# A change to a kernel

A Trainium2 kernel in Tile. Each change is traced through the code before it is run; then its result is given, and at the end why.

## The inputs

From the reference program:

~~~python
kernel_name = 'mk_xattn_seq_d4_seqx_r4_3a6ed1'
~~~

The reference program's inputs, by name, type and shape:

~~~text
x: float32 [4, 1024, 288]
ctx_1152: float32 [4, 64, 288]
mask_BxSxS2_ff0: float32 [4, 1024, 64]
L0_xattn_ln1_g: float32 [288]
L0_xattn_ln1_b: float32 [288]
L0_xattn_wq1: float32 [288, 288]
L0_xattn_bq1: float32 [288]
L0_xattn_wk1: float32 [288, 288]
L0_xattn_bk1: float32 [288]
L0_xattn_wv1: float32 [288, 288]
L0_xattn_bv1: float32 [288]
L0_xattn_wo1: float32 [288, 288]
L0_xattn_bo1: float32 [288]
L0_xattn_ln2_g: float32 [288]
L0_xattn_ln2_b: float32 [288]
L0_xattn_wq2: float32 [288, 288]
L0_xattn_bq2: float32 [288]
L0_xattn_wk2: float32 [288, 288]
L0_xattn_bk2: float32 [288]
L0_xattn_wv2: float32 [288, 288]
L0_xattn_bv2: float32 [288]
L0_xattn_wo2: float32 [288, 288]
L0_xattn_bo2: float32 [288]
L0_xattn_ln3_g: float32 [288]
L0_xattn_ln3_b: float32 [288]
L0_xattn_wfc1: float32 [1152, 288]
L0_xattn_bfc1: float32 [1152]
L0_xattn_wfc2: float32 [288, 1152]
L0_xattn_bfc2: float32 [288]
L1_xattn_Wq: float32 [288, 288]
L1_xattn_Wk: float32 [288, 288]
L1_xattn_Wv: float32 [288, 288]
L1_xattn_Wo: float32 [288, 288]
L1_xattn_Wk_vip: float32 [288, 288]
L1_xattn_Wv_vip: float32 [288, 288]
L1_xattn_Wo_vip: float32 [288, 288]
L2_xattn_ln1_g: float32 [288]
L2_xattn_ln1_b: float32 [288]
L2_xattn_Wq1: float32 [288, 288]
L2_xattn_Wk1: float32 [288, 288]
L2_xattn_Wv1: float32 [288, 288]
L2_xattn_Wo1: float32 [288, 288]
L2_xattn_bo1: float32 [288]
L2_xattn_ln2_g: float32 [288]
L2_xattn_ln2_b: float32 [288]
L2_xattn_Wq2: float32 [288, 288]
L2_xattn_Wk2: float32 [288, 288]
L2_xattn_Wv2: float32 [288, 288]
L2_xattn_Wo2: float32 [288, 288]
L2_xattn_bo2: float32 [288]
L2_xattn_ln3_g: float32 [288]
L2_xattn_ln3_b: float32 [288]
L2_xattn_Wff1: float32 [288, 2304]
L2_xattn_bff1: float32 [2304]
L2_xattn_Wff2: float32 [1152, 288]
L2_xattn_bff2: float32 [288]
L3_xattn_ln1_g: float32 [288]
L3_xattn_ln1_b: float32 [288]
L3_xattn_wq1: float32 [288, 288]
L3_xattn_bq1: float32 [288]
L3_xattn_wk1: float32 [288, 288]
L3_xattn_bk1: float32 [288]
L3_xattn_wv1: float32 [288, 288]
L3_xattn_bv1: float32 [288]
L3_xattn_wo1: float32 [288, 288]
L3_xattn_bo1: float32 [288]
L3_xattn_ln2_g: float32 [288]
L3_xattn_ln2_b: float32 [288]
L3_xattn_wq2: float32 [288, 288]
L3_xattn_bq2: float32 [288]
L3_xattn_wk2: float32 [288, 288]
L3_xattn_bk2: float32 [288]
L3_xattn_wv2: float32 [288, 288]
L3_xattn_bv2: float32 [288]
L3_xattn_wo2: float32 [288, 288]
L3_xattn_bo2: float32 [288]
L3_xattn_ln3_g: float32 [288]
L3_xattn_ln3_b: float32 [288]
L3_xattn_wfc1: float32 [1152, 288]
L3_xattn_bfc1: float32 [1152]
L3_xattn_wfc2: float32 [288, 1152]
L3_xattn_bfc2: float32 [288]
~~~

## The kernel

This version passes the check below. Parts that the changes do not touch are left out, as marked.

~~~python
import math
from contextlib import ExitStack, contextmanager, nullcontext
import concourse.bass as bass
import concourse.tile as tile
from concourse import mybir, bass_isa
from concourse.masks import make_identity
from concourse._compat import with_exitstack
F32 = mybir.dt.float32
BF16 = mybir.dt.bfloat16
I32 = mybir.dt.int32
AF = mybir.ActivationFunctionType
ALU = mybir.AluOpType
AX = mybir.AxisListType
PSUM = bass.MemoryType.PSUM
P = 128
B, S, C, H, D, T, FF = 4, 1024, 288, 16, 18, 64, 1152
NTB = S // P
NT = B * NTB
CK, NC3 = 96, 3
HP = 32
NG = 4
N_VIP = T - 4
MAGIC = 12582912.0
# ... lines 24 to 29 stand in the diff
        self.tc, self.nc = tc, tc.nc
        nc = self.nc
        self.cp = ctx.enter_context(tc.tile_pool(name="const", bufs=1))
        self.wk = None
        self.sm = ctx.enter_context(tc.tile_pool(name="small", bufs=4))
        self.idf = self.cp.tile([P, P], F32, name="idf")
# ... lines 36 to 49 left out
    def work(self, name, bufs=2):
# ... lines 51 to 53 left out
        self.wk = outer
    def ps2(self):
        return self.pa.tile([P, 2, 512], F32, tag="A", name="ps2")
    def ps1(self, dt=F32):
        return self.pb.tile([P, 512 if dt == F32 else 1024], dt, tag="B", name="ps1")
    def tmp(self, n, tag, dt=F32):
        return self.wk.tile([P, n], dt, tag=tag, name=tag)
# ... lines 61 to 89 left out
    def ln_apply(self, b, j, stats, g, beta):
        nc = self.nc
        mv, rstd = stats
# ... lines 93 to 118 left out
        sc = self.stat([P, 1], "sc")
# ... lines 120 to 143 left out
            "T": pool.tile([width, n_in // width, n_out + 1], BF16, name=f"{name}T"),
# ... lines 145 to 150 left out
    def quant_weight(self, pool, w, wd, bias, col0=0):
# ... lines 152 to 156 left out
        wn = pool.tile([CK, oc, n_in], F32, tag=f"wn{oc}", name="wn")
        nc.sync.dma_start(wn, wd.rearrange("(c p) i -> p c i", p=CK))
        mx = self.sm.tile([CK, oc], F32, tag="wmx", name="wmx")
        mn = self.sm.tile([CK, oc], F32, tag="wmn", name="wmn")
        nc.vector.tensor_reduce(mx, wn, AX.X, ALU.max)
        nc.vector.tensor_reduce(mn, wn, AX.X, ALU.min)
# ... lines 163 to 171 left out
        for c in range(oc):
            t = self.wk.tile([CK, n_in], F32, tag=f"wt{n_in}", name="wt")
            nc.vector.tensor_scalar(t, wn[:, c, :], rsw[:, c : c + 1], MAGIC, ALU.mult, ALU.add)
# ... lines 175 to 228 left out
        ps = self.ps1()
# ... lines 230 to 233 left out
    def row_tile(self, ap, i):
        return ap[i * HP : (i + 1) * HP]
    def scores_qk(self, qT, kT, g, qt, i):
        ps = self.ps2()
# ... lines 238 to 246 left out
    def exp_step(self, pool, qT, kT, v, acc, g, qh, kt, scale, rounded):
        nc = self.nc
        for pr in range(2):
            ps = self.ps2()
            for j in range(2):
                i = 2 * pr + j
# ... lines 253 to 265 left out
            for j in range(2):
                i = 2 * pr + j
                nc.tensor.matmul(
                    acc[i * HP : (i + 1) * HP, :],
# ... lines 270 to 278 left out
        ps = self.ps1()
# ... lines 280 to 284 left out
    def pad_tile(self, pool, name, one=False):
        t = pool.tile([P, H, HP], F32, name=name)
# ... lines 287 to 301 left out
    def ctx_keys_T(self, kbd, pairs, bias=None):
        nc = self.nc
        nc.gpsimd.memset(kbd, 0.0)
        for g in range(NG):
# ... lines 306 to 316 left out
            for i in range(4):
                rows = slice(i * HP, (i + 1) * HP)
# ... lines 319 to 331 left out
        ps = self.ps2()
# ... lines 333 to 368 left out
    def per_head(self, ap, n):
        return ap.unsqueeze(2).to_broadcast([P, H, n])
# ... lines 371 to 374 left out
    def quant_self(self, L, w):
        tc, nc = self.tc, self.nc
        with tc.tile_pool(name=f"{L}aw", bufs=1) as wp, tc.tile_pool(name=f"{L}at", bufs=1) as at:
# ... lines 378 to 380 left out
            wo = self.qweight(wp, C, C, CK, "wo")
            with tc.tile_pool(name=f"{L}an", bufs=2) as np_, self.work(f"{L}anw"):
                for n, k in enumerate("qkv"):
                    self.quant_weight(np_, wqkv, w[f"w{k}1"], w[f"b{k}1"], n * C)
                self.quant_weight(np_, wo, w["wo1"], w["bo1"])
            with tc.tile_pool(name=f"{L}ep", bufs=3) as ep, self.work(f"{L}ak"):
                qpad = at.tile([P, NTB, H, HP], F32, name="qpad")
                nc.gpsimd.memset(qpad, 0.0)
                kpads = [self.pad_tile(at, f"kpad{n}", one=True) for n in range(2)]
                v = at.tile([P, NTB, H, HP], F32, name="v")
                nc.gpsimd.memset(v, 0.0)
                nc.gpsimd.memset(v[:, :, :, D : D + 1], 1.0)
                for b in range(B):
                    self.quant_self_attn(b, at, ep, w, g1, b1, wqkv, wo, qpad, kpads, v)
    def quant_ctx(self, L, w, ctxT, mask):
        tc, nc = self.tc, self.nc
        with ExitStack() as es:
            wp = es.enter_context(tc.tile_pool(name=f"{L}cw", bufs=1))
            ct = es.enter_context(tc.tile_pool(name=f"{L}ct", bufs=1))
            g2 = self.load_bc(wp, w["ln2_g"], C, "g2")
            b2 = self.load_bc(wp, w["ln2_b"], C, "b2")
            wq = self.qweight(wp, C, C, CK, "wq2")
            wo = self.qweight(wp, C, C, CK, "wo2")
            msk = ct.tile([P, NT, T], F32, name="msk")
            for b in range(B):
                nc.sync.dma_start(
                    msk[:, b * NTB : (b + 1) * NTB, :], mask[b].rearrange("(t p) k -> p t k", p=P)
# ... lines 408 to 411 left out
            with tc.tile_pool(name=f"{L}cn", bufs=2) as np_, self.work(f"{L}cnw"):
                self.quant_weight(np_, wq, w["wq2"], w["bq2"])
                self.quant_weight(np_, wo, w["wo2"], w["bo2"])
# ... lines 415 to 418 left out
                wv2 = self.load_w(np_, w["wv2"], C, "wv2")
# ... lines 420 to 429 left out
            for b in range(B):
                stats = self.ln_stats(b, 1e-5)
# ... lines 432 to 470 left out
    def quant_ff(self, L, w, out):
        tc, nc = self.tc, self.nc
        x = self.x
        with ExitStack() as es:
            wp = es.enter_context(tc.tile_pool(name=f"{L}fw", bufs=1))
            g3 = self.load_bc(wp, w["ln3_g"], C, "g3")
# ... lines 477 to 483 left out
            for b in range(B):
                stats = self.ln_stats(b, 1e-5)
                for j in range(NTB):
# ... lines 487 to 490 left out
                    qs = self.stat([P, 1], "qs")
# ... lines 492 to 507 left out
    def quant_self_attn(self, b, at, ep, w, g1, b1, wqkv, wo, qpad, kpads, v):
# ... lines 509 to 513 left out
        stats = self.ln_stats(b, 1e-6)
# ... lines 515 to 573 left out
    def vip_block(self, w, ctxT):
# ... lines 575 to 580 left out
        ):
# ... lines 582 to 590 left out
            with tc.tile_pool(name="vn", bufs=1) as np_:
# ... lines 592 to 604 left out
                for n, k in enumerate(("Wv", "Wv_vip")):
                    wv = self.load_w(np_, w[k], C, k)
# ... lines 607 to 717 left out
    def linear_residual(self, a, w, bias, t):
        nc = self.nc
        aT = self.wk.tile([CK, NC3, P], F32, tag="aT", name="aT")
        self.transpose_f32(aT, a, CK, NC3)
        ps = self.ps1()
# ... lines 723 to 730 left out
    def fq_self_attn(self, w):
        tc, nc = self.tc, self.nc
        with ExitStack() as es:
# ... lines 734 to 736 left out
            wo = self.load_w(gp, w["Wo1"], C, "wo")
# ... lines 738 to 741 left out
            with tc.tile_pool(name="f1w", bufs=1) as wp, tc.tile_pool(name="f1n", bufs=2) as np_:
# ... lines 743 to 745 left out
                for b in range(B):
                    stats = self.ln_stats(b, 1e-5)
# ... lines 748 to 750 left out
                        hT = self.wk.tile([CK, NC3, P], F32, tag="aT", name="aT")
# ... lines 752 to 763 left out
            sums = gp.tile([P, NT, H], F32, name="sums")
# ... lines 765 to 827 left out
            for b in range(B):
# ... lines 829 to 848 left out
                for j in range(NTB):
                    nc.vector.tensor_scalar(a[:, j, :], a[:, j, :], pv, None, ALU.mult)
                    self.linear_residual(a[:, j, :], wo, bo, b * NTB + j)
    def fq_ctx_attn(self, w, ctxT):
        tc, nc = self.tc, self.nc
        with ExitStack() as es:
# ... lines 855 to 857 left out
            wo = self.load_w(gp, w["Wo2"], C, "wo")
# ... lines 859 to 866 left out
            with tc.tile_pool(name="f2n", bufs=1) as np_:
                ctx = self.load_ctx(np_, ctxT)
                wkv = self.load_w(np_, w["Wkv2"], 2 * C, "wkv")
                kv = np_.tile([P, B, 2 * C], F32, name="kv")
                kmx = np_.tile([P, B, 2], F32, name="kmx")
                knm = np_.tile([P, B, 2], F32, name="knm")
                for b in range(B):
# ... lines 874 to 877 left out
                    y = kv[:, b, :].rearrange("p (m n) -> p m n", m=2)
# ... lines 879 to 882 left out
                for b in range(B):
                    yk, yv = kv[:, b, :C], kv[:, b, C:]
# ... lines 885 to 891 left out
                    for i in range(4):
                        rows = slice(i * HP, (i + 1) * HP)
# ... lines 894 to 900 left out
            with tc.tile_pool(name="f2w", bufs=1) as wp:
                g2 = self.load_bc(wp, w["ln2_g"], C, "g2")
                b2 = self.load_bc(wp, w["ln2_b"], C, "b2")
                wq = self.load_w(wp, w["Wq2"], C, "wq")
                for b in range(B):
                    stats = self.ln_stats(b, 1e-5)
                    for j in range(NTB):
                        t = b * NTB + j
                        h = self.ln_apply(b, j, stats, g2, b2)
                        hT = self.wk.tile([CK, NC3, P], F32, tag="aT", name="aT")
# ... lines 911 to 914 left out
                        self.min_max(mx[:, t, :], nmn[:, t, :], qn[:, t, :].unsqueeze(1))
            q = self.global_params(gp, mx, nmn, "qq")
            qstep = gp.tile([P, 1], F32, name="qstep")
            nc.vector.tensor_scalar(qstep, q["d"], SCALE, None, ALU.mult)
            nm = gp.tile([P, NT, H], F32, name="nm")
            sums = gp.tile([P, NT, H], F32, name="sums")
# ... lines 921 to 945 left out
            for t in range(NT):
# ... lines 947 to 949 left out
                nc.gpsimd.tensor_copy(qp[:, :, D : D + 1], nm[:, t, :].unsqueeze(2))
# ... lines 951 to 966 left out
                self.linear_residual(a, wo, bo, t)
    def fq_ff(self, w):
# ... lines 969 to 975 left out
        ):
            g3 = self.load_bc(wp, w["ln3_g"], C, "g3")
# ... lines 978 to 983 left out
            for b in range(B):
                stats = self.ln_stats(b, 1e-5)
                for hf in range(2):
                    hT = ft.tile([CK, NC3, 512], F32, tag="hT", name="hT")
                    for j in range(4):
                        h = self.ln_apply(b, hf * 4 + j, stats, g3, b3)
# ... lines 990 to 1009 left out
                    for j in range(4):
                        t = b * NTB + hf * 4 + j
# ... lines 1012 to 1017 left out
        self.tc, self.nc, self.wk = net.tc, net.nc, None
        for k in ("cp", "sm", "idf", "idb", "ones", "x"):
            setattr(self, k, getattr(net, k))
class Fast(Net):
# ... lines 1022 to 1044 left out
    def watch_range(self, lo, hi, t, name):
        nc = self.nc
        p = t.shape[0]
        ext = self.sm.tile([p, 2], F32, tag="ext", name=name)
        nc.vector.tensor_reduce(ext[:, 0:1], t, AX.X, ALU.max)
        nc.vector.tensor_reduce(ext[:, 1:2], t, AX.X, ALU.min)
        nc.vector.tensor_scalar(ext[:, 0:1], ext[:, 0:1], hi, None, ALU.is_gt)
        nc.vector.tensor_scalar(ext[:, 1:2], ext[:, 1:2], lo, None, ALU.is_lt)
        n = self.n_bad
        self.n_bad += 1
        nc.vector.tensor_tensor(self.bad[:p, n : n + 1], ext[:, 0:1], ext[:, 1:2], ALU.max)
    @staticmethod
    def weave(gens, width, every):
        gens, active, rounds = list(gens), [], 0
        while gens or active:
            if gens and len(active) < width and (rounds % every == 0 or not active):
                active.append(gens.pop(0))
            rounds += 1
            for g in list(active):
                if next(g, gens) is gens:
                    active.remove(g)
    def run_stages(self, stages):
        state = [{"next": 0, "busy": 0, "done": set()} for _ in stages]
        active, mode = [], None
# ... lines 1069 to 1079 left out
        def begin():
            for st, sg in zip(state, stages):
                while (
                    st["busy"] < sg[1]
                    and st["next"] < len(sg[0])
                    and sg[2](st["next"], [x["done"] for x in state])
                ):
                    n = st["next"]
                    t = free["p"]
                    active.append(
                        {"st": st, "sg": sg, "n": n, "at": t, "end": None, "kind": None}
                    )
                    st["next"] += 1
# ... lines 1093 to 1095 left out
        while active:
            now = free["p"]
            ready = [a for a in active if a["at"] <= now]
# ... lines 1099 to 1101 left out
            late = [a for a in ready if a["kind"] not in (None, SIDE, mode)]
            same = [a for a in ready if a not in late]
            if late and (not same or now - min(a["at"] for a in late) > 6.0):
                a = min(late, key=lambda a: a["at"])
                mode = a["kind"]
                free["a"] = max(free["a"], now) + 1.3
            else:
                a = min(same, key=lambda a: (a["kind"] not in (SIDE, GELU), stages.index(a["sg"])))
# ... lines 1110 to 1124 left out
        assert all(len(st["done"]) == len(sg[0]) for st, sg in zip(state, stages))
# ... lines 1126 to 1133 left out
        sc = self.sm.tile([P, m], F32, tag=f"sc{tag}", name="sc", bufs=6)
# ... lines 1135 to 1150 left out
        per, most = (min(m, 2), kc) if kc == NC3 else (1, 5)
# ... lines 1152 to 1174 left out
    def norm_stats_of(self, t0, m, eps):
        try:
            at = self.norm_stats_slow(t0, m, eps)
            while True:
                next(at)
# ... lines 1180 to 1207 left out
    def norm_dve(self, h, t, stats, j, g, beta):
        nc = self.nc
        rstd, nmr = stats
        nc.vector.tensor_scalar(
            h, self.x[:, t, :], rstd[:, j : j + 1], nmr[:, j : j + 1], ALU.mult, ALU.add
        )
        nc.vector.tensor_tensor(h, h, g, ALU.mult)
        nc.vector.tensor_tensor(h, h, beta, ALU.add)
    def norm_apply(self, h, t, stats, g, beta, t0=None):
        nc = self.nc
        rstd, nmr = stats
        j = t % NTB if t0 is None else t - t0
        nc.scalar.activation(
            h, self.x[:, t, :], AF.Identity, bias=nmr[:, j : j + 1], scale=rstd[:, j : j + 1]
        )
        nc.gpsimd.tensor_tensor(h, h, g, ALU.mult)
        nc.gpsimd.tensor_tensor(h, h, beta, ALU.add)
    def round_levels(self, h, tag):
        nc = self.nc
        _, m, n = h.shape
        sc = self.sm.tile([P, m], F32, tag=f"sc{tag}", name="sc", bufs=10)
        nc.vector.tensor_reduce(sc, h, AX.X, ALU.max, apply_absolute_value=True)
# ... lines 1230 to 1236 stand in the diff
            nc.vector.tensor_scalar(q[:, j, :], t, MAGIC, None, ALU.subtract)
        return q, sc
    def turn_levels(self, q, width, qT):
        nc = self.nc
        _, m, n = q.shape
        kc = n // width
        ps = self.ps1(BF16)
        for j in range(m):
            for c in range(kc):
                k = j * kc + c
                nc.tensor.transpose(
                    ps[:width, k * P : (k + 1) * P], q[:, j, c * width : (c + 1) * width], self.idb
                )
        nc.scalar.copy(
            qT.rearrange("p c (a t) -> p a c t", a=m),
            ps[:width, : m * kc * P].rearrange("p (a c t) -> p a c t", a=m, c=kc),
        )
    def level_weight(self, pool, np_, parts, n_in, width, name, p=CK, spread=True):
# ... lines 1255 to 1257 left out
        w = {"T": pool.tile([width, kc, n_out], BF16, name=f"{name}T")}
# ... lines 1259 to 1262 left out
        for wd, bias in parts:
# ... lines 1264 to 1267 left out
            wn = np_.tile([p, oc, n_in], F32, tag=f"wn{oc}", name="wn")
            nc.sync.dma_start(wn, wd.rearrange("(c p) i -> p c i", p=p))
            mx = self.sm.tile([p, oc], F32, tag="wmx", name="wmx")
            mn = self.sm.tile([p, oc], F32, tag="wmn", name="wmn")
            nc.vector.tensor_reduce(mx, wn, AX.X, ALU.max)
            nc.vector.tensor_reduce(mn, wn, AX.X, ALU.min)
# ... lines 1274 to 1287 left out
            self.watch_range(-256.0, 1.0, lo, "wext")
            for c in range(oc):
                t = self.wk.tile([p, n_in], F32, tag=f"wt{n_in}", name="wt")
                nc.vector.tensor_scalar(t, wn[:, c, :], rsw[:, c : c + 1], MAGIC, ALU.mult, ALU.add)
# ... lines 1292 to 1330 left out
    def level_pieces(self, np_, wd, n_in, width, p, put, sw, bias=None):
# ... lines 1332 to 1335 left out
        per = max(1, 1152 // n_in)
# ... lines 1337 to 1340 left out
            terms = np_.tile([p, 4, N_TERMS], BF16, name="wterms")
        src = wd.rearrange("(c p) i -> p c i", p=p)
        def load(c0):
            m = min(per, oc - c0)
            wn = np_.tile([P, 1152], F32, tag="wn", name="wn", bufs=3)
            wn = wn[:p, : m * n_in].rearrange("p (c i) -> p c i", c=m)
# ... lines 1347 to 1353 stand in the diff
            if c0 + 2 * per < oc:
                loaded.append(load(c0 + 2 * per))
            st = self.sm.tile([P, 6, 4], F32, tag="wps", name="wps", bufs=2)
            mx, mn, rsw, lo, hi = (st[:p, k, :m] for k in range(5))
            s = sw[:, c0 : c0 + m]
            nc.vector.tensor_reduce(mx, wn, AX.X, ALU.max)
            nc.vector.tensor_reduce(mn, wn, AX.X, ALU.min)
# ... lines 1361 to 1367 left out
            self.watch_range(-256.0, 1.0, lo, "wext")
# ... lines 1369 to 1376 left out
            ahead = None
            for n in range(len(runs) + 1):
                now = ahead
                if n < len(runs):
                    c, k0 = runs[n]
                    t = wn[:, c, k0 * width : min((k0 + run) * width, n_in)]
# ... lines 1383 to 1393 left out
                    ahead = (q, c, k0)
                if now:
                    q, c, k0 = now
# ... lines 1397 to 1414 left out
    def three_parts(self, d, outs):
        nc = self.nc
        for k, o in enumerate(outs):
            nc.gpsimd.tensor_copy(o, d.unsqueeze(2).to_broadcast(list(o.shape)))
            if k < 2:
                nc.gpsimd.tensor_tensor(d, d, o[:, :, 0], ALU.subtract)
    def ctx_aside(self, w, ctxT, mask, cw, np_):
        nc = self.nc
        small = np_.tile([P, 2 * NG + 3], F32, name="csm")
        bq, bk, swo = small[:, :NG], small[:, NG : 2 * NG], small[:CK, 2 * NG :]
        nc.sync.dma_start(bq, w["bq2p"])
# ... lines 1426 to 1439 stand in the diff
            wq["sw"],
        )
        yield from self.level_pieces(
            np_, w["wo2"], C, CK, CK, lambda c: (wo["T"][:, :, c * CK : (c + 1) * CK], False), swo
# ... lines 1444 to 1460 stand in the diff
                    ps[:, : B * T].rearrange("p (b k) -> p b k", b=B),
                    lhsT=wk[:, k, :],
                    rhs=ctx[:, k, :, 0, :],
                    start=(k == 0),
                    stop=(k == NC3 - 1),
                )
            for i in range(4):
                rows = slice(i * HP, (i + 1) * HP)
                nc.vector.tensor_scalar(
                    kg[rows, :, i % 2 * T : (i % 2 + 1) * T],
                    ps[rows, : B * T].rearrange("p (b k) -> p b k", b=B),
# ... lines 1472 to 1501 stand in the diff
                rows = slice(r * T, (r + 1) * T)
                v = lambda ap: ap[rows].rearrange("p (j r d) -> p j r d", r=2, d=D)[:, :, r]
                nc.vector.tensor_tensor(vb[rows, :, r, :D], v(ps[:, :C]), v(bv), ALU.add)
                nc.vector.memset(vb[rows, :, r, D : D + 1], 1.0)
            nc.sync.dma_start(cw["vbd"][:, b], vb)
# ... lines 1507 to 1523 left out
        at = 0
# ... lines 1525 to 1538 left out
    def level_residual(self, qT, sc, w, t, j, bias=None):
        nc = self.nc
        ps = self.ps1()
        self.mm(ps[:, :C], qT[:, :, j * P : (j + 1) * P], w["T"], 0, C)
        y = self.wk.tile([P, C], F32, tag="y", name="y", bufs=2)
        nc.vector.scalar_tensor_tensor(y, ps[:, :C], sc[:, j : j + 1], w["sw"], ALU.mult, ALU.mult)
        if bias is not None:
            nc.vector.tensor_tensor(y, y, bias, ALU.add)
        nc.gpsimd.tensor_tensor(self.x[:, t, :], self.x[:, t, :], y, ALU.add)
# ... lines 1548 to 1557 left out
    def quant_self(self, L, w, beside, ready, early):
        tc, nc = self.tc, self.nc
        with ExitStack() as es:
# ... lines 1561 to 1564 left out
            if ready is not None:
                wqk = []
                for k in "qk":
                    m = {"T": wp.tile([CK, NC3, NG * P], BF16, name=f"w{k}1T")}
# ... lines 1569 to 1573 left out
                    wqk.append(m)
                wv, wo = (
# ... lines 1576 to 1578 left out
            else:
                with self.psum8(f"{L}w"), tc.tile_pool(name=f"{L}an", bufs=2) as np_, self.work(f"{L}anw"):
                    wqk = []
                    for k in "qk":
# ... lines 1583 to 1587 left out
                        wqk.append(m)
                    wv = self.level_weight(wp, np_, [(w["wv1"], w["bv1"])], C, CK, "wv1")
                    wo = self.level_weight(wp, np_, [(w["wo1"], w["bo1"])], C, CK, "wo1")
# ... lines 1591 to 1595 left out
            spare = beside(pool(f"{L}ap", 1))
            def levels(b):
# ... lines 1598 to 1601 left out
                stats = self.norm_stats(b, 1e-6)
                yield
                hs, qs = {}, {}
                def norms(k):
                    h = hs[k] = self.wk.tile([P, 2, C], F32, tag="h", name="h")
                    for n in range(2):
                        t, hn = b * NTB + 2 * k + n, h[:, n, :]
                        if b == 0:
                            self.norm_apply(hn, t, stats, g1, b1)
                            continue
                        self.norm_dve(hn, t, stats, 2 * k + n, g1, b1)
# ... lines 1613 to 1615 left out
                qs[0] = self.round_levels(hs[0], "i")
                yield
                for k in range(NTB // 2):
                    if k == 0:
                        norms(2)
                    if k + 1 < NTB // 2:
                        qs[k + 1] = self.round_levels(hs[k + 1], "i")
                    cols = slice(k * 2 * P, (k + 1) * 2 * P)
                    q, sc = qs[k]
                    self.turn_levels(q, CK, hT[:, :, cols])
                    scs.append(sc)
# ... lines 1627 to 1632 left out
            def values(b):
                st = state[b]
                v = at.tile([P, NTB, H * (D + 1) + HP - D - 1], F32, tag="v", name="v")
# ... lines 1636 to 1639 left out
                for j in range(NTB):
                    ps = self.ps1()
                    self.mm(ps[:, :C], st["hT"][:, :, j * P : (j + 1) * P], wv["T"], 0, C)
                    y = self.tmp(C, "y")
                    sc = st["sc"][j // 2][:, j % 2 : j % 2 + 1]
                    nc.vector.scalar_tensor_tensor(
                        y, ps[:, :C], sc, wv["sw"], ALU.mult, ALU.mult
                    )
                    nc.gpsimd.tensor_tensor(
                        vh[:, j, :, :D], self.heads(y), self.heads(wv["b"]), ALU.add
                    )
                    yield
            def operands(b, g):
                st = state[b]
                qk = []
                for k, m in zip("qk", wqk):
                    d = at.tile([P, S], F32, tag=f"{k}T", name=f"{k}T")
                    qk.append(d)
                    for hf in range(2):
                        cols = slice(hf * 512, (hf + 1) * 512)
# ... lines 1660 to 1671 left out
                        )
                        nc.vector.tensor_scalar(
                            d[:, cols], d[:, cols], m["b"][:, g : g + 1], None, ALU.add
                        )
                        yield
# ... lines 1677 to 1698 stand in the diff
                    nc.tensor.transpose(
                        ps[:, tt * P : (tt + 1) * P], o[:, tt * P : (tt + 1) * P], self.idf
                    )
                o = ps.rearrange("p (t i d) -> p t i d", t=4, i=4)
                t0 = b * NTB + qh * 4
                r = self.sm.tile([P, 4, 4, 1], F32, tag="rc", name="rc", bufs=2)
# ... lines 1705 to 1711 left out
                    ALU.mult,
                )
                m = t0 // 4 * NG + g
                rf = r.rearrange("p t i o -> p (t i o)")
                nc.vector.tensor_reduce(ext[:, 0, m : m + 1], rf, AX.X, ALU.max)
# ... lines 1717 to 1730 stand in the diff
            late, done = [], []
            def weigh(b, g, qh, kt, es_):
                st = state[b]
                if kt == 0:
                    st["acc"] = self.ps1()
                acc = st["acc"]
                for i in range(4):
                    h = 4 * g + i
                    nc.tensor.matmul(
                        acc[i * HP : (i + 1) * HP, :],
                        lhsT=st["v"][:, kt, h * (D + 1) : h * (D + 1) + HP],
# ... lines 1742 to 1747 left out
                if kt == NTB - 1:
                    o = self.wk.tile([P, 512], F32, tag="oT", name="oT", bufs=1)
                    nc.vector.tensor_copy(o, acc)
                    done.append((b, g, qh, o))
            def turn_heads():
                b, g, qh, o = done.pop()
                heads_done(b, g, qh, o)
                if g == NG - 1:
                    side.append(output(b, qh))
# ... lines 1757 to 1759 left out
            for b in range(B):
# ... lines 1761 to 1763 left out
                for g in range(NG):
                    if g + 1 < NG:
                        side.insert(0, operands(b, g + 1))
                    elif b + 1 < B:
                        while side:
                            step()
                        side.append(operands(b + 1, 0))
                    if g == 1 and b + 1 < B:
                        side.append(levels(b + 1))
                        side.append(values(b + 1))
                    elif g == 1:
                        side.append(early())
                    qT, kT = state[b]["qk", g]
                    for qh in range(2):
                        for kt in range(NTB):
# ... lines 1779 to 1788 left out
                            for ps in pss:
                                e = ep.tile([P, 2, 512], F32, tag="e", name="e")
                                nc.scalar.activation(e, ps, AF.Exp, scale=SCALE)
                                es_.append(e)
                            late.append((b, g, qh, kt, es_))
# ... lines 1794 to 1799 left out
            run(spare)
            while side:
                step()
            self.watch_range(self.R_MIN, self.R_MAX, ext.rearrange("p a n -> p (a n)"), "wt")
# ... lines 1804 to 1806 left out
        w = {"T": pool.tile(list(T_.shape), BF16, name=f"{name}T")}
# ... lines 1808 to 1814 left out
    def quant_net(self, L, w, ctxT, mask, out, ready=None, vip=None):
        tc, nc = self.tc, self.nc
        with ExitStack() as es:
# ... lines 1818 to 1821 left out
            cw = {
                "wq": {
                    "T": wp.tile([CK, NC3, NG * P], BF16, name="wq2T"),
                    "sw": wp.tile([P, NG], F32, name="wq2sw"),
                },
                "wo": {"T": wp.tile([CK, NC3, C], BF16, name="wo2T")},
                "swo": dr.tile([C], F32, name="swo"),
                "kb": wp.tile([P, B, NG, 2], F32, name="kb"),
                "kbd": dr.tile([P, B, NG, 2 * T], F32, name="kbdd"),
                "vbd": dr.tile([P, B, 8, 2, HP], F32, name="vbdd"),
# ... lines 1832 to 1841 left out
            g2 = self.load_bc(wp, w["ln2_g"], C, "g2")
            b2 = self.load_bc(wp, w["ln2_b"], C, "b2")
# ... lines 1844 to 1847 left out
            def early():
                for b in range(2):
                    made[b] = yield from self.norm_stats_slow(b * NTB, NTB, 1e-5)
                qs = []
                for k in range(2):
                    h = self.wk.tile([P, 2, C], F32, tag="h", name="h")
                    for n in range(2):
                        t = 2 * k + n
                        self.norm_dve(h[:, n, :], t, made[0], t, g2, b2)
                    yield
                    qs.append(self.round_levels(h, "i"))
                    yield
                for k, (q, sc) in enumerate(qs):
                    cols = slice(k * 2 * P, (k + 1) * 2 * P)
                    self.turn_levels(q, CK, made["hT"][:, :, cols])
# ... lines 1863 to 1868 left out
            for k, v in (("sw", cw["swo"]), ("b", w["bo2"])):
                cw["wo"][k] = fp.tile([P, C], F32, name=f"wo2{k}")
                nc.sync.dma_start(cw["wo"][k], v.partition_broadcast(P))
            nb, m, nf = (2, 1, 3) if vip else (3, 1, 6)
            g3 = self.load_bc(fp, w["ln3_g"], C, "g3")
# ... lines 1874 to 1881 left out
            ff_gens = self.ff_stage(g3, b3, w1, w2, tops, out, m, nf)
# ... lines 1883 to 1895 left out
            stages = [
                (ff_gens, nf, lambda i, d: i * m // 4 in d[1], lambda: (pb, ff_work)),
                (list(self.ctx_stage(cw, g2, b2, cp, nb, made)), nb, lambda i, d: True, None),
            ]
            if vip:
                vb = pool(f"{L}pv", 4, space=PSUM)
            es.enter_context(self.work(f"{L}rk"))
            if vip:
# ... lines 1904 to 1906 left out
                def vip_pools():
                    if not vk:
                        prep.close()
                        vk.append(pool("vk", 2))
                    return vb, vk[0]
                stages += [
                    ([self.vip_aside(vw, ctxT, vd, pk)], 1, lambda i, d: True, lambda: (vb, pk)),
# ... lines 1914 to 1923 left out
            for t, what in ((rext, "wt"),) + (((ext, "vwx"),) if vip else ()):
                self.watch_range(
                    self.R_MIN, self.R_MAX, t.rearrange("p a n -> p (a n)"), what
                )
            self.watch_range(0.17, 3e38, tops, "ftop")
    def ctx_stage(self, cw, g2, b2, pool, nb, made):
        nc = self.nc
        wq, wo, kb = cw["wq"], cw["wo"], cw["kb"]
        keys, there = {}, {0: 0, 1: 0}
        stats = {b: made[b] for b in there}
        loop = {"taken": False}
        def fetch(b):
            kbd = pool.tile([P, NG, 2 * T], F32, tag="kbd", name="kbd")
            vbd = pool.tile([P, 8, 2, HP], F32, tag="vbd", name="vbd")
# ... lines 1938 to 1940 left out
        def tokens(b, hf):
            t0 = b * NTB + hf * 4
            if hf == 0 and b not in there:
                stats[b] = self.norm_stats(b, 1e-5)
                there[b] = yield "d8.5", None, SIDE
            while b not in there:
                yield "x1", None, SIDE
            if t0 == 0:
                hT, srep = made["hT"], made["srep"]
# ... lines 1950 to 1958 stand in the diff
                    two = sc[:, j : j + 2]
                    cols = self.scale_cols(two, nc.gpsimd)
                    yield "g.9", None
                    self.over_tokens(two, srep[:, j * P : (j + 2) * P], cols)
                    yield "p.5&a.4", 0 if j == 0 else None, SIDE
            a = self.wk.tile([P, 4, C], F32, tag="h", name="a", bufs=nb)
            while loop["taken"]:
                yield "x1", None, SIDE
# ... lines 1967 to 1972 left out
            qs, es_, os_ = {}, {}, {}
            tq, te, to = {-1: None}, {-1: 0}, {-1: 0}
            for n in range(NG + 3):
                g = n
                if g < NG:
# ... lines 1978 to 1986 left out
                    qs[g] = self.wk.tile([P, 512], F32, tag="qcT", name="qcT")
                    nc.vector.tensor_tensor(qs[g], ps, srep, ALU.mult)
                    tq[g] = yield "p.65&d.7", tq[g - 1], EXP if n else None
                g = n - 1
                if 0 <= g < NG:
                    e = es_[g] = self.wk.tile([P, 2, 512], F32, tag="ec", name="ec")
                    for pr in range(2):
                        rows = slice(pr * 64, (pr + 1) * 64)
                        ps = self.ps1()
                        nc.tensor.matmul(
                            ps, lhsT=kbd[rows, g, :], rhs=qs[g][rows, :], start=True, stop=True
                        )
                        nc.scalar.activation(
                            e[:, pr, :], ps, AF.Exp, bias=kb[:, b, g, pr : pr + 1], scale=SCALE
                        )
                    te[g] = yield "p.9&a1.1", te[g - 1] if g else 0
                g = n - 2
                if 0 <= g < NG:
                    ps = self.ps1()
                    for pr in range(2):
                        nc.tensor.matmul(
                            ps[pr * 64 : (pr + 1) * 64, :],
                            lhsT=vbd[:, 2 * g + pr].rearrange("p r d -> p (r d)"),
                            rhs=es_[g][:, pr, :],
# ... lines 2011 to 2017 left out
                if 0 <= g < NG:
# ... lines 2019 to 2031 left out
                    self.add_bias(t0 + g, wo["b"])
                    yield ("p.85 d1.2", None, SIDE) if g + 1 == NG else ("p.85 d1.2", 0)
            loop["taken"] = False
            m = 2 * b + hf
# ... lines 2036 to 2038 left out
            aT, sc = yield from self.levels(a, None, CK, "x", 0, nb)
            for j in range(4):
                self.level_residual(aT, sc, wo, t0 + j, j)
                yield "p.4 d.5 g.8", 0 if j < 3 else None
        for b in range(B):
            for hf in range(2):
                yield tokens(b, hf)
    def ff_stage(self, g3, b3, w1, w2, tops, out, m, nb):
        nc = self.nc
        x = self.x
        stats, there = {}, {}
        def tokens(t0):
            s0 = t0 // 4 * 4
            if t0 == s0:
                stats[t0] = self.norm_stats_of(t0, 4, 1e-5)
                there[t0] = yield "d5.5", None, SIDE
            while s0 not in there:
                yield "x1", None, SIDE
            h = self.wk.tile([P, m, C], F32, tag="fh", name="h", bufs=min(nb, 5))
            for j in range(m):
                self.norm_apply(h[:, j, :], t0 + j, stats[s0], g3, b3, s0)
            yield f"a{0.6 * m}&g{1.6 * m}", None, SIDE
# ... lines 2061 to 2064 left out
            for j in range(m):
# ... lines 2066 to 2080 left out
                if j + 1 < m:
                    yield "p1.5&d2.0", 0
            nc.vector.tensor_reduce(top, tops3, AX.X, ALU.max)
            nc.vector.tensor_tensor(top, top, sc, ALU.mult)
            yield "p1.5&d2.3&g.8", None, GELU
# ... lines 2086 to 2089 left out
            yield f"a{1.3 * m + 0.2}", None, SIDE
            fT, fc = yield from self.levels(ff, am, P, "f", 0, nb)
            for j in range(m):
                t = t0 + j
                self.level_residual(fT, fc, w2, t, j)
# ... lines 2095 to 2098 left out
    def scale_cols(self, sc, eng=None):
        cols = []
        for j in range(sc.shape[1]):
            cols.append(self.tmp(P, "scol"))
# ... lines 2103 to 2106 left out
    def over_tokens(self, sc, srep=None, cols=None):
        nc = self.nc
        m = sc.shape[1]
        ps = self.ps1()
# ... lines 2111 to 2119 left out
    def pair_keys(self, kbd, pairs, bias=None):
        nc = self.nc
        for g in range(NG):
# ... lines 2123 to 2133 left out
            for i in range(4):
                rows = slice(i * HP, (i + 1) * HP)
# ... lines 2136 to 2142 left out
    def prob_shift(self, gp, tp, top, sums, step):
# ... lines 2144 to 2149 left out
        self.watch_range(self.R_MIN, self.R_MAX, r, "wr")
# ... lines 2151 to 2167 left out
        ps = self.ps1(BF16)
# ... lines 2169 to 2180 left out
        ps = self.ps1()
# ... lines 2182 to 2209 left out
    def key_parts(self, pool, scratch):
        nc = self.nc
        one = pool.tile([P, 4], F32, name="kp1")
# ... lines 2213 to 2229 left out
        for k in range(2):
            nc.vector.tensor_copy(ind[:, k, k], one.unsqueeze(1).to_broadcast([P, 4, 4]))
            nc.vector.tensor_copy(flat[:, k, :, k, 0, :], one.unsqueeze(1).to_broadcast([P, 4, 4]))
# ... lines 2233 to 2238 left out
    def vip_aside(self, w, ctxT, vd, np_):
        nc = self.nc
        own = []
        for n, keys in enumerate((slice(0, N_VIP), slice(N_VIP, T))):
# ... lines 2243 to 2247 left out
            own.append(c)
# ... lines 2249 to 2253 left out
        def spread(dst, pairs):
# ... lines 2255 to 2265 left out
            for i in range(4):
                rows = slice(i * HP, (i + 1) * HP)
# ... lines 2268 to 2271 left out
        def loads(g):
            wk = [columns(n, g, f"wk{n}") for n in ("Wk", "Wk_vip")]
            wv = [columns(n, g, f"wv{n}") for n in ("Wvp", "Wv_vipp")]
            wos = []
            for n in ("Wop", "Wo_vipp"):
                wos.append(np_.tile([P, C], F32, tag=n, name=n))
                nc.sync.dma_start(wos[-1], w[n][g * P : (g + 1) * P, :])
            return wk, wv, wos
        ahead = loads(0)
        yield "x5", None
        for g in range(NG):
            wk, wv, wos = ahead
            if g + 1 < NG:
                ahead = loads(g + 1)
# ... lines 2286 to 2290 left out
            spread(ts[0], list(zip(own, wk)))
            nc.sync.dma_start(vd["kbd"][:, :, g, :], ts[0])
            yield "p2.6 d1.2", 0
            for n in range(2):
                spread(ts[1 + n], [(own[n], wv[n])])
                yield "p1.3 d1.2", 0 if n == 0 else None
            for b in range(B):
                vt = np_.tile([P, 2, C], F32, tag="vt", name="vt", bufs=2)
                pss = [self.ps1() for _ in range(2)]
                for n in range(2):
                    for pr in range(2):
                        rows = slice(pr * 64, (pr + 1) * 64)
                        nc.tensor.matmul(
                            pss[pr][:, :C],
# ... lines 2305 to 2313 left out
    def vip_tokens(self, t0, wq, vd, parts, ext):
# ... lines 2315 to 2327 left out
        yield "p3.9&a1.9", None, EXP
        while vd["users"] and vd["batch"] != b:
            yield "x1", None, EXP
        if not vd["users"] and vd["batch"] != b:
# ... lines 2332 to 2335 left out
            vd["now"], vd["batch"] = (kbd, vo), b
# ... lines 2337 to 2340 left out
        kbd, vo = vd["now"]
        e = self.wk.tile([P, 8, w], F32, tag="ev", name="ev")
        for g0 in range(0, NG, 2):
            pss = [self.ps1() for _ in range(2)]
            for g in range(2):
                for pr in range(2):
                    rows = slice(pr * 64, (pr + 1) * 64)
                    nc.tensor.matmul(
                        pss[pr][:, g * w : (g + 1) * w],
# ... lines 2350 to 2362 left out
        ps = self.ps1()[:, :w]
# ... lines 2364 to 2409 left out
    def fq_attn(self, w, ctxT, beside):
        tc, nc = self.tc, self.nc
        x = self.x
        with ExitStack() as es:
# ... lines 2414 to 2433 left out
            def context(np_):
# ... lines 2435 to 2439 left out
                wv = self.load_w(np_, w["Wv2"], C, "wv")
# ... lines 2441 to 2443 left out
                kv = np_.tile([P, B, C], F32, name="kv")
# ... lines 2445 to 2506 left out
            ):
# ... lines 2508 to 2512 left out
                stats = {}
# ... lines 2514 to 2517 left out
                    hT = self.wk.tile([P, 3, 2 * P], F32, tag="aT", name="aT")
# ... lines 2519 to 2523 left out
                for t0 in range(0, NT, 2):
                    ahead = turned(t0 + 2) if t0 + 2 < NT else None
# ... lines 2526 to 2549 left out
    def fq_passes(self, w, q, step, raw, rawq, qmx, qmn, side, aside):
        tc, nc = self.tc, self.nc
        with ExitStack() as es:
            pool = lambda name, bufs, **k: es.enter_context(tc.tile_pool(name=name, bufs=bufs, **k))
            gp = pool("f1h", 1)
            wo = gp.tile([P, NG, C], F32, name="wo")
# ... lines 2556 to 2571 left out
            sums = tp.tile([P, NT, H], F32, name="sums")
            r = tp.tile([P, NT, H], F32, name="rs")
            tmx = tp.tile([P, B], F32, name="tmx")
            with (
                tc.tile_pool(name="f1l", bufs=3) as ld,
                tc.tile_pool(name="f1a", bufs=1) as at,
# ... lines 2578 to 2580 left out
            ):
# ... lines 2582 to 2668 left out
                spare = iter(())
                for b in range(B):
                    ahead = levels(b + 1) if b + 1 < B else first_values()
# ... lines 2672 to 2707 left out
                    spare = largest(b)
# ... lines 2709 to 2748 left out
            kzs.append(at.tile([P, 2, S], BF16, name="kz1"))
            nc.gpsimd.memset(kzs[1], 0.0)
            g2 = self.load_bc(at, w["ln2_g"], C, "g2")
            b2 = self.load_bc(at, w["ln2_b"], C, "b2")
# ... lines 2753 to 2834 left out
    def fq_tail(self, w, kq, keep, rawq, mx, nmn, beside):
        tc, nc = self.tc, self.nc
        with ExitStack() as es:
            pool = lambda name, bufs, **k: es.enter_context(tc.tile_pool(name=name, bufs=bufs, **k))
            gp, dr = pool("f2g", 1), pool("f2d", 1, space=bass.MemoryType.DRAM)
            wo = gp.tile([P, NG, C], F32, name="wo")
# ... lines 2841 to 2852 left out
                sums = qp.tile([P, NT, H], F32, name="sums")
# ... lines 2854 to 2913 left out
            g3 = self.load_bc(wp, w["ln3_g"], C, "g3")
# ... lines 2915 to 2967 left out
            def forward(t0):
                stats = self.norm_stats_of(t0, 4, 1e-5)
# ... lines 2970 to 3013 left out
            spare = beside(pool("f2p", 1))
# ... lines 3015 to 3173 left out
~~~

## The check

Each version is built for the chip and then run in the instruction-level simulator with its race detector on. The run must end, and the outputs must be finite and agree with the reference within bounds. A version can fail by a data race, a semaphore race, a deadlock, NaN or inf, wrong values, a read of memory that it has not written, or a refusal by the build. The simulator fills memory that was never written with NaN and refuses most reads of bytes that still belong to an earlier tile. Tile gives a tile its slot at its first write; tiles of one tag take their slots in the order in which the code first writes them, while other ready work may be reordered; a deadlock over slots is found when the kernel is built. The race detector takes semaphore waits and drains, with what follows from them, as order. Queue order serves between TensorE's matmuls and transposes, except in the row-tile case below; on another engine it does not order a compute instruction's write after an earlier compute instruction's read, whatever the distance. It also counts as data races, when nothing orders them, two engines on one PSUM bank and 32-partition quadrant, reads included; two matmuls from different row tiles of one tiling mode into one bank and quadrant; and two Pool instructions in which different Q7 cores both read or both write the same 16 partitions, the cores being counted from each operand's start partition. A wait on an engine's compute instruction covers its earlier compute instructions. Most reads of SBUF or PSUM bytes last written under another tensor's name are refused, padding included.

## Change 1, to the kernel above

~~~diff
--- before.py
+++ after.py
@@ -24,6 +24,7 @@
 SCALE = 1.0 / math.sqrt(D)
 N_TERMS = 6
 EXP, GELU, SIDE = "exp", "gelu", "side"
+IDLE = "idle"
 CB = (C + N_TERMS) // NC3
 class Net:
     def __init__(self, ctx, tc):
@@ -1230,7 +1231,7 @@
         nc.vector.tensor_scalar(sc, sc, 1.0 / 127.0, 1e-8, ALU.mult, ALU.add)
         rs = self.stat([P, m], f"rs{tag}")
         nc.vector.reciprocal(rs, sc)
-        q = self.wk.tile([P, m, n], BF16, tag=f"q{tag}", name="q")
+        q = self.wk.tile([P, m, n], BF16, tag="qr", name="q")
         for j in range(m):
             t = h[:, j, :]
             nc.vector.tensor_scalar(t, t, rs[:, j : j + 1], MAGIC, ALU.mult, ALU.add)
@@ -1347,7 +1348,7 @@
             nc.sync.dma_start(wn, src[:, c0 : c0 + m, :])
             return m, wn
         loaded = [load(c0) for c0 in range(0, oc, per)[:2]]
-        yield
+        yield IDLE
         yield
         for c0 in range(0, oc, per):
             m, wn = loaded.pop(0)
@@ -1426,14 +1427,22 @@
         nc.sync.dma_start(bk, w["bk2"])
         bv = self.load_bc(np_, w["bv2"], C, "bv2")
         ctx = self.load_ctx(np_, ctxT)
-        for b in range(B):
-            m = np_.tile([P, NTB * T], F32, tag="kv", name="msk")
+        def kv(name):
+            return np_.tile([P, NTB * T], F32, tag="kv", name=name, bufs=2)
+        def mask_of(b):
+            m = kv("msk")
             nc.sync.dma_start(
                 m.rearrange("p (t k) -> p t k", k=T), mask[b].rearrange("(t p) k -> p t k", p=P)
             )
+            return m
+        ms = [mask_of(0), mask_of(1)]
+        yield IDLE
+        yield
+        for b in range(B):
+            self.watch_range(0.0, 0.0, ms[b], "mext")
+            if b + 2 < B:
+                ms.append(mask_of(b + 2))
             yield
-            yield
-            self.watch_range(0.0, 0.0, m, "mext")
         wq, wo = cw["wq"], cw["wo"]
         yield from self.level_pieces(
             np_, w["wq2p"], C, CK, P, lambda c: (wq["T"][:, :, c * P : (c + 1) * P], False),
@@ -1444,17 +1453,31 @@
         )
         nc.sync.dma_start(cw["swo"].rearrange("(c p) -> p c", p=CK), swo)
         kb = cw["kb"]
-        for g in range(NG):
+        def keys_of(g):
             wk = np_.tile([P, 1152], F32, tag="wn", name="wn", bufs=3)
             wk = wk[:CK, : NC3 * P].rearrange("p (c o) -> p c o", c=NC3)
             nc.sync.dma_start(
                 wk, w["wk2"].rearrange("(c p) o -> p c o", p=CK)[:, :, g * P : (g + 1) * P]
             )
-            kg = np_.tile([P, NTB * T], F32, tag="kv", name="kg")
-            kg = kg.rearrange("p (b k) -> p b k", b=B)
+            kg = kv("kg").rearrange("p (b k) -> p b k", b=B)
             nc.gpsimd.memset(kg, 0.0)
-            yield
-            yield
+            return wk, kg
+        def values_of(b):
+            vb = kv("vb").rearrange("p (j r d) -> p j r d", r=2, d=HP)
+            nc.gpsimd.memset(vb, 0.0)
+            return vb
+        ahead = keys_of(0)
+        yield IDLE
+        yield
+        for g in range(NG):
+            wk, kg = ahead
+            if g + 1 < NG:
+                ahead = keys_of(g + 1)
+            else:
+                wv = np_.tile([P, 1152], F32, tag="wn", name="wn", bufs=3)
+                wv = wv[:CK, : NC3 * C].rearrange("p (c o) -> p c o", c=NC3)
+                nc.sync.dma_start(wv, w["wv2"].rearrange("(c p) o -> p c o", p=CK))
+                ahead = values_of(0)
             ps = self.ps1()
             for k in range(NC3):
                 nc.tensor.matmul(
@@ -1472,30 +1495,26 @@
                     bk[rows, g : g + 1], None, ALU.add,
                 )
             yield
+            ps = self.ps1()
             for pr in range(2):
                 rows = slice(pr * 64, (pr + 1) * 64)
-                ps = self.ps1()
                 for b in range(B):
+                    n = pr * B + b
                     nc.tensor.matmul(
-                        ps[:, b : b + 1], lhsT=kg[rows, b, :], rhs=bq[rows, g : g + 1],
+                        ps[:, n : n + 1], lhsT=kg[rows, b, :], rhs=bq[rows, g : g + 1],
                         start=True, stop=True,
                     )
-                nc.vector.tensor_scalar(
-                    kb[:, :, g, pr : pr + 1], ps[:, :B].unsqueeze(2), SCALE, None, ALU.mult
-                )
-                yield
+            nc.vector.tensor_scalar(
+                kb[:, :, g, :], ps[:, : 2 * B].rearrange("p (r b) -> p b r", b=B), SCALE, None,
+                ALU.mult,
+            )
             nc.vector.tensor_scalar(kg, kg, wq["sw"][:, g : g + 1], None, ALU.mult)
             nc.sync.dma_start(cw["kbd"][:, :, g, :], kg)
             yield
-        wv = np_.tile([P, 1152], F32, tag="wn", name="wn", bufs=3)
-        wv = wv[:CK, : NC3 * C].rearrange("p (c o) -> p c o", c=NC3)
-        nc.sync.dma_start(wv, w["wv2"].rearrange("(c p) o -> p c o", p=CK))
-        yield
         for b in range(B):
-            vb = np_.tile([P, NTB * T], F32, tag="kv", name="vb")
-            vb = vb.rearrange("p (j r d) -> p j r d", r=2, d=HP)
-            nc.gpsimd.memset(vb, 0.0)
-            yield
+            vb = ahead
+            if b + 1 < B:
+                ahead = values_of(b + 1)
             ps = self.ps1()
             self.mm(ps[:, :C], ctx[:, :, b].rearrange("p c r k -> p c (r k)"), wv, 0, C)
             for r in range(2):
@@ -1677,22 +1696,18 @@
                 st["qk", g] = qk
             def output(b, hf):
                 a = state[b]["a"][hf]
-                now = None
-                for j in range(0, 4 + 2, 2):
-                    ahead = None
-                    if j < 4:
-                        ahead = self.round_levels(a[:, j : j + 2, :], "o")
-                    if now:
-                        q, sc = now
-                        aT = self.wk.tile([CK, NC3, 2 * P], BF16, tag="qTo", name="aT", bufs=1)
-                        self.turn_levels(q, CK, aT)
+                qs = []
+                for j in range(0, 4, 2):
+                    qs.append(self.round_levels(a[:, j : j + 2, :], "o"))
                     yield
-                    if now:
-                        for n in range(2):
-                            t = b * NTB + hf * 4 + j - 2 + n
-                            self.level_residual(aT, sc, wo, t, n, wo["b"])
-                            yield
-                    now = ahead
+                for j, (q, sc) in zip((0, 2), qs):
+                    aT = self.wk.tile([CK, NC3, 2 * P], BF16, tag="qTo", name="aT", bufs=1)
+                    self.turn_levels(q, CK, aT)
+                    yield
+                    for n in range(2):
+                        t = b * NTB + hf * 4 + j + n
+                        self.level_residual(aT, sc, wo, t, n, wo["b"])
+                        yield
             def heads_done(b, g, qh, o):
                 ps = self.ps2()[:, 0, :]
                 for tt in range(4):
@@ -1717,14 +1732,19 @@
                 nc.vector.tensor_reduce(ext[:, 1, m : m + 1], rf, AX.X, ALU.min)
             state = {}
             side = []
+            rest = {"next": None}
+            def spare_piece():
+                rest["next"] = next(spare, None)
             def step(n=1):
                 while side and n:
                     if next(side[0], side) is side:
                         side.pop(0)
                     else:
                         n -= 1
+                        if rest["next"] == IDLE:
+                            spare_piece()
                 if n:
-                    next(spare, None)
+                    spare_piece()
             def run(gen):
                 for _ in gen:
                     pass
@@ -1950,9 +1970,13 @@
             else:
                 h = self.wk.tile([P, 4, C], F32, tag="h", name="h", bufs=nb)
                 for j in range(4):
-                    self.norm_apply(h[:, j, :], t0 + j, stats[b], g2, b2)
+                    if t0 == 4:
+                        self.norm_dve(h[:, j, :], t0 + j, stats[b], t0 + j, g2, b2)
+                    else:
+                        self.norm_apply(h[:, j, :], t0 + j, stats[b], g2, b2)
                     if j % 2:
-                        yield "a1.1&g3.2", 0 if j == 1 else None, SIDE
+                        cost = "d2.4" if t0 == 4 else "a1.1&g3.2"
+                        yield cost, 0 if j == 1 else None, SIDE
                 hT, sc = yield from self.levels(h, None, CK, "x", 0, nb, SIDE)
                 srep = self.wk.tile([P, 512], F32, tag="srep", name="srep", bufs=nb)
                 for j in (0, 2):
~~~

### Trace

1. Hunks in order.
- H1: new constant `IDLE`.
- H2: `round_levels` output `q` moves from tags `qi` and `qo` to one tag `qr` in `self.wk`.
- H3: the first `yield` of `level_pieces` carries `IDLE`.
- H4: `ctx_aside` masks: tag `kv` in `np_` now has `bufs=2`; two masks are loaded ahead.
- H5: `keys_of` and `values_of` prefetch `wk` (tag `wn`, 3 slots), `kg` and `vb` (tag `kv`); `wv` is loaded at g = 3.
- H6: one `ps1()` for both `pr` values, columns `pr * B + b`; one read into `kb[:, :, g, :]`; two yields go.
- H7: the `vb` loop takes `ahead`.
- H8: `output` rounds both halves before turning either.
- H9: `step` takes an extra `spare` piece after `IDLE`.
- H10: `norm_dve` in place of `norm_apply` at `t0 == 4`.

2. H6, the operands. `rows = slice(pr * 64, (pr + 1) * 64)`, `lhsT=kg[rows, b, :]`, `rhs=bq[rows, g : g + 1]`. `kg` is [128, 512] viewed as [128, 4, 128], so `lhsT` is [64, 128]: K = 64, M = 128, N = 1.
- pr = 0: operands start at partition 0; outputs go to columns 0 to 3 on partitions 0 to 127.
- pr = 1: operands start at partition 64; outputs go to columns 4 to 7 on partitions 0 to 127.
The Trainium skill, TensorE: Matmul & The Clock Gate, says the row of the tile position comes from the partition where the operands start. So pr = 0 and pr = 1 are row tiles 0 and 64 of the same 64-row by 128-column mode.

3. H6, the bank. `ps1()` is `self.pb.tile([P, 512], F32, tag="B")`, which is 2048 bytes a partition, one bank. Before the change, `ps = self.ps1()` stood inside the `pr` loop, so each row tile had its own tile and the `tensor_scalar` read followed each. After it, one tile serves eight matmuls, at bytes 0 to 31 of one bank, in all four quadrants.

4. Is matmul n = 4 (pr = 1, b = 0) ordered after n = 3 (pr = 0, b = 3)?
- They write bytes 12 to 15 and 16 to 19, so they share no byte.
- Both read `kg` and `bq` only.
- Both run on TensorE, and the check accepts queue order there except across row tiles of one tiling mode in one bank and quadrant.
- The VectorE read that stood between them is gone. The only read of `ps` now comes after n = 7.
- Could an operand wait supply the order? n = 4 waits on the VectorE writes of `kg[64:128]` (i = 2, 3). Those writes wait on the earlier key matmuls, which precede n = 0, and not on n = 0 to 3.
- No `yield` lies between the two loops, so no other work is traced in between.
The Trainium skill, PSUM — Partial Sum Buffer, states that different row tiles cannot use one bank at the same time and that software must synchronise them; it measured a collision error or silently wrong sums. The check lists this pair as a data race. It arises at g = 0, the first trip, and again at g = 1, 2, 3.

5. H6, values apart from the race. Each matmul has `start=True, stop=True` and nothing accumulates. Clearing the bits leaves the data, so columns 0 to 7 all hold results. `ps[:, :8].rearrange("p (r b) -> p b r", b=4)` gives [128, 4, 2] with element (b, r) at column 4r + b, equal to `n`. `kb[:, :, g, :]` is [128, 4, 2]. Shapes and indices agree, and a VectorE read of PSUM is legal.

6. H4, slots of `kv`. m0 takes slot 0 and m1 slot 1. At b = 0 `watch_range` reads m0, then `mask_of(2)` needs the slot of m0, whose readers are already traced. b = 1 loads m3 after the read of m1. b = 2 and 3 load nothing. `ms[2]` and `ms[3]` exist by then through `append`. Growth is one slot of 512 × 4 = 2048 bytes a partition; the total cannot be formed from the printed lines.

7. H5 and H7, slots. `kg0` follows m2, already read. At g = 0, `kg1` is memset while `kg0` is live: two tiles in two slots. At g = 1, `kg2` needs the slot of `kg0`, whose last reader, the DMA to `cw["kbd"]`, was traced at g = 0. At g = 3, `vb0` takes the slot of `kg2`. At b = 0, `vb1` takes that of `kg3`; at b = 2, `vb3` that of `vb1`. For `wn`: `wk0` and `wk1` are live, then `wk3` and `wv`, at most two of three slots. `wv` is written by its DMA before `self.mm` reads it, and every `kg` and `vb` is fully memset before use. No wait points forward in these sequences.

8. H2 and H8, tag `qr`. The slot count of this work pool is set in lines left out; `work` defaults to 2.
- `output`: q0 and q1 are live, then both are turned, so two slots suffice.
- `levels`: `qs[0]`, then `qs[1]` before `turn_levels(qs[0])`, also two live; `early` holds two.
- Can they overlap? `step` advances only `side[0]`. `output`, `levels`, `values` and `early` are appended, so each runs to its end before the next starts. Only `operands` is inserted in front, and its printed lines call no `round_levels`.
- All three pass [128, 2, 288] and `q` is bf16, so the slot size is unchanged.
No four-tile overlap follows from the printed lines.

9. H8, scales. `sc` has tag `sco` with `bufs=10`, two live. `aT` has one slot; the second `aT` follows both `level_residual` reads of the first. Token indices: j = 0 gives `t` = base, base + 1, and j = 2 gives base + 2, base + 3. The old loop gave `j - 2 + n` for j = 2, 4, the same four tokens.

10. H1, H3, H9. `next(spare, None)` returns `IDLE` or `None`. An extra piece only moves trace order, and `run(spare)` drains the rest. `ps1()` tiles in `ctx_aside`: the key `ps` is written and read before its `yield`, and the H6 `ps` likewise, so neither is held across a yield. Other drivers of `level_pieces` are left out; `weave` and `step` test identity with a sentinel, which a string does not match.

11. H10. `t0 == 4` is b = 0, hf = 1. `norm_dve` gets column `t0 + j` = 4 to 7; `norm_apply` used `t % NTB` = 4 to 7. `stats[0]` is `made[0]`, made over `NTB` = 8 token tiles, so the columns exist. The three VectorE operations on `h` depend on each other through the tile and Tile sets those waits. The parser of the cost string `"d2.4"` is left out; its form matches `"d8.5"`.

12. Weighing. Steps 5 to 11 show no fault in the printed lines. Open points are space in `np_` and the slot count of `qr`, which would stop the build, but neither follows from what is printed. Step 4 holds on every schedule: two row tiles of one mode write one bank and the same quadrants with no semaphore between them. The build should succeed, and the race detector should report the pair n = 3 and n = 4, or an earlier pr = 0 matmul with n = 4, at g = 0 of the first `ctx_aside`. The forecast is a data race.

Verdict before the run: it fails with a data race (chance of passing: 5 in 100).

### Result

The version failed with a data race.

~~~text
PsumBankConflict: PSUM bank conflict (core 0): PE WRITE(ps1_2558) and the earlier PE WRITE(ps1_2558) both use PSUM bank 6, partitions 0-31, and nothing orders them: the earlier instruction is PE instruction #1251 and engine PE is only synchronized with PE instructions through #1239. PSUM collision: two Tensor Engine matmuls from different row tiles (stationary operands at SBUF partitions 0 and 64, tiling mode 64x128) write the same PSUM bank quadrant (partitions 0-127 and 0-127) without ordering. The PE array runs different row tiles of one tiling mode concurrently; on trn2 this is NRT error 1004 (PSUM_COLLISION) at 4 or more fp32 columns per matmul and silently wrong sums at 1-2 columns.
Prior Instruction I-2562 :  PE Matmult out=[dt.float32@ps1_2558_set+3:[[512, 128], [1, 1]]] in=[dt.float32@csm_766_set:[[11, 64], [1, 1]], dt.float32@kg_2015_set+384:[[512, 64], [1, 128]]] start_tensor_calc=True stop_tensor_calc=True tile_size=(64, 128) tile_position=(0, 0) 
Current Instruction I-2563 :  PE Matmult out=[dt.float32@ps1_2558_set+4:[[512, 128], [1, 1]]] in=[dt.float32@csm_766_set+704:[[11, 64], [1, 1]], dt.float32@kg_2015_set+32768:[[512, 64], [1, 128]]] start_tensor_calc=True stop_tensor_calc=True tile_size=(64, 128) tile_position=(64, 0) 
~~~

## Trying a fix

Step 4 found this fault. Instruction I-2562 writes column 3 from row tile (0, 0), and I-2563 writes column 4 from (64, 0), both in `ps1_2558`, bank 6, mode 64x128. A repair must give each `pr` its own tile, read before the next.

~~~diff
--- before.py
+++ after.py
@@ -1496,17 +1496,15 @@
                 )
             yield
-            ps = self.ps1()
             for pr in range(2):
                 rows = slice(pr * 64, (pr + 1) * 64)
+                ps = self.ps1()
                 for b in range(B):
-                    n = pr * B + b
                     nc.tensor.matmul(
-                        ps[:, n : n + 1], lhsT=kg[rows, b, :], rhs=bq[rows, g : g + 1],
+                        ps[:, b : b + 1], lhsT=kg[rows, b, :], rhs=bq[rows, g : g + 1],
                         start=True, stop=True,
                     )
-            nc.vector.tensor_scalar(
-                kb[:, :, g, :], ps[:, : 2 * B].rearrange("p (r b) -> p b r", b=B), SCALE, None,
-                ALU.mult,
-            )
+                nc.vector.tensor_scalar(
+                    kb[:, :, g, pr : pr + 1], ps[:, :B].unsqueeze(2), SCALE, None, ALU.mult
+                )
             nc.vector.tensor_scalar(kg, kg, wq["sw"][:, g : g + 1], None, ALU.mult)
             nc.sync.dma_start(cw["kbd"][:, :, g, :], kg)
~~~

Each row tile now has its own `ps1()` tile. If both take one slot, the second waits for the VectorE read of the first, which waits for its matmuls. Only one tile is live at a time, so no slot count grows, and both columns of `kb` are still written. The prefetches and the removed yield stay. The simulator stopped early, so a later race or wrong value may have been hidden, but the trace found none. Chance of passing: 89 in 100.

The patched version passed the check.

The run confirms that the patched version passes the check; it was not run on a chip. The patch cures the fault and gives up only the shared `ps` tile of H6 and its merged read into `kb`. "must give each `pr` its own tile" is too strong: a wait between the row tiles would also serve. "Only one tile is live at a time" holds only for the order of the code within this loop. In different slots, the second tile may be written before the first is read, which is safe because the banks differ. Outside the loop, `st["acc"] = self.ps1()` stays live across steps.

## Why change 1 failed

The rule comes from the Trainium skill, PSUM — Partial Sum Buffer: different row tiles must not use one bank at once, and software must keep them apart. Before the change, one `ps` per `pr`, with its own VectorE read, protected these matmuls: the second tile took another bank or waited for that read.

A chip is exposed too (not run): with one column per matmul, overlapping writes give silently wrong sums.

The trace in hindsight. The forecast of the failing run was right. Step 4 decided it, on steps 2 and 3, and step 12 named the reported pair, n = 3 and n = 4, at g = 0. Steps 6, 8, 10 and 11 rested on left-out lines: the space total of `np_`, the slot count of `qr`, the other drivers of `level_pieces` and the parser of `"d2.4"`. The runs settle these for the check: the build succeeded, and the patched version keeps all of them and passes. Step 5's merged read into `kb[:, :, g, :]` is absent from the patched version, so no run confirms its values.

To carry over. When a change merges PSUM tiles by hoisting an allocation out of a loop, check whether the matmuls that now share the bank take operands from different start partitions. Matmuls from different row tiles of one tiling mode must not write the same bank and quadrant, even at disjoint columns, without a wait or an explicit drain between them; separate PSUM banks avoid the pair.
